# A change to a kernel

A Trainium2 kernel in Tile. Each change is traced through the code before it is run; then its result is given, and at the end why.

## The inputs

From the reference program:

~~~python
kernel_name = 'mk_decoder_preln_d2_seqx_r4_5f9f77'
~~~

The reference program's inputs, by name, type and shape:

~~~text
x: float32 [8, 112, 512]
ctx_2048: float32 [8, 375, 512]
mask_BxS2_ik0: int32 [8, 375]
mask_BxS2_bk0: bool [8, 375]
L0_attn_wq: float32 [512, 512]
L0_attn_bq: float32 [512]
L0_attn_wk: float32 [512, 512]
L0_attn_bk: float32 [512]
L0_attn_wv: float32 [512, 512]
L0_attn_bv: float32 [512]
L0_attn_wo: float32 [512, 512]
L0_attn_bo: float32 [512]
L0_xattn_Wq: float32 [512, 512]
L0_xattn_bq: float32 [512]
L0_xattn_Wk: float32 [512, 512]
L0_xattn_bk: float32 [512]
L0_xattn_Wv: float32 [512, 512]
L0_xattn_bv: float32 [512]
L0_xattn_Wo: float32 [512, 512]
L0_xattn_bo: float32 [512]
L0_xattn_ln_gamma: float32 [512]
L0_xattn_ln_beta: float32 [512]
L0_xattn_residual_scale: float32 []
L0_ffn_ln1_w: float32 [512]
L0_ffn_ln2_w: float32 [512]
L0_ffn_Wq: float32 [512, 4096]
L0_ffn_Wk: float32 [512, 512]
L0_ffn_Wv: float32 [512, 512]
L0_ffn_Wo: float32 [4096, 512]
L0_ffn_Wr: float32 [512, 32]
L0_ffn_expert_bias: float32 [32]
L0_ffn_Wg: float32 [32, 512, 256]
L0_ffn_Wu: float32 [32, 512, 256]
L0_ffn_Wd: float32 [32, 256, 512]
L0_ffn_Wsg: float32 [512, 256]
L0_ffn_Wsu: float32 [512, 256]
L0_ffn_Wsd: float32 [256, 512]
L1_attn_Wq: float32 [512, 512]
L1_attn_Wk: float32 [512, 512]
L1_attn_Wv: float32 [512, 512]
L1_attn_Wo: float32 [512, 512]
L1_attn_learnable_bias: float32 [32, 256]
L1_attn_softmax_offset: float32 [32]
L1_xattn_norm_w: float32 [512]
L1_xattn_wq: float32 [512, 512]
L1_xattn_wk: float32 [512, 512]
L1_xattn_wv: float32 [512, 512]
L1_xattn_wo: float32 [512, 512]
L1_xattn_wg: float32 [512, 512]
L1_ffn_w_gate: float32 [2048, 512]
L1_ffn_w_up: float32 [2048, 512]
L1_ffn_w_down: float32 [512, 2048]
~~~

## The kernel

This version passes the check below. Parts that the changes do not touch are left out, as marked.

~~~python
from contextlib import ExitStack, contextmanager
from functools import partial
from itertools import chain
import numpy as np
import concourse.bass as bass
import concourse.tile as tile
from concourse import mybir
from concourse._compat import with_exitstack
from concourse.masks import make_causal_mask, make_identity
FP = mybir.dt.float32
BF = mybir.dt.bfloat16
U8 = mybir.dt.uint8
# ... lines 13 to 17 left out
P = 128
B, S, D = 8, 112, 512
S2 = 375
NT = B * S
NTT = NT // P
HALF = NT // 2
HB = B // 2
KC = D // P
NKC = 3
KEYS = S2 // NKC
TAIL = 96
EARLY = S2 - TAIL
NEXP, NI, TOPK = 32, 256, 8
# ... lines 31 to 33 left out
NROWS = 4
SLOTS_MIN = 66
SLOTS = -(-NBLK // NWB) * NWB
# ... lines 37 to 40 left out
def decoder(ctx: ExitStack, tc: tile.TileContext, a, out: bass.AP):
# ... lines 42 to 58 left out
    V, A, G, T = (Engine(e) for e in (nc.vector, nc.scalar, nc.gpsimd, nc.tensor))
    @contextmanager
    def in_order():
        Engine.pinned = True
        yield
        Engine.pinned = False
# ... lines 65 to 68 left out
    sm = ctx.enter_context(tc.tile_pool(name="sm", bufs=3))
    rowp = ctx.enter_context(tc.tile_pool(name="rowp", bufs=3))
    work = [None]
    ps = ctx.enter_context(tc.tile_pool(name="ps", bufs=2, space=PSUM))
    @contextmanager
    def phase(name, waits="pool"):
        with tc.tile_pool(name=name, bufs=1, reuse_waits=waits) as stay, tc.tile_pool(
            name=f"{name}w", bufs=2, reuse_waits=waits
# ... lines 77 to 79 left out
    bank = [ps.tile([P, 512], FP, tag=f"bank{i}", name=f"bank{i}", bufs=1) for i in range(8)]
# ... lines 81 to 84 left out
    def mm_ps():
        return bank[turn("mm")]
    def sc_ps():
        return bank[2 + turn("sc")]
    def tp_ps():
        return bank[4 + turn("tp")]
    def o_ps():
        return bank[6:]
    def one_mm_ps():
        return bank[0]
    def sums_ps():
        return bank[1]
    four = bank[2:4] + bank[6:]
    def four_heads(lhs, rhs, m, n):
        for c in range(KC):
            for j in range(4):
                rows = slice(32 * j, 32 * j + 32)
                T.matmul(four[j][:m, c * n : (c + 1) * n], lhs(c)[rows], rhs(c)[rows],
                                 start=True, stop=True)
        return [bank[:m, : KC * n].rearrange("p (c k) -> p c k", c=KC) for bank in four]
# ... lines 105 to 117 left out
    bq0, bk0, bq1, bk1, ln1w, ln2w, normw = (cols[:, 4 * i : 4 * i + 4] for i in range(7))
    shape_consts = const.tile([P, 4 * S + P + 12], FP, tag="shape_consts", name="shape_consts")
    nc.sync.dma_start(shape_consts, a["shape_consts"])
    cos0, sin0, cos1, sin1 = (shape_consts[:, i * S : (i + 1) * S] for i in range(4))
    rot1 = shape_consts[:, 4 * S : 4 * S + P]
    mask4 = shape_consts[:, 4 * S + P : 4 * S + P + 4]
    mask8 = shape_consts[:, 4 * S + P + 4 : 4 * S + P + 12]
    ident = const.tile([P, P], FP, tag="ident", name="ident")
    make_identity(nc, ident)
    causal = const.tile([S, S], FP, tag="causal", name="causal")
    make_causal_mask(nc, causal, NEG)
    eps = {}
    for e in (1e-5, 1e-10, 1e-11):
# ... lines 131 to 160 stand in the diff
    def transpose_tile(hT, src, t, weight=None):
        tp = tp_ps()
        for c in range(KC):
            T.transpose(tp[:, c * P : (c + 1) * P], src[:, c * P : (c + 1) * P], ident)
        dst = hT[:, :, t * P : (t + 1) * P]
        tpv = tp.rearrange("p (c q) -> p c q", c=KC)
        if weight is None:
            A.copy(dst, tpv)
        else:
            V.tensor_tensor(dst, tpv, weight.unsqueeze(2).to_broadcast([P, KC, P]), ALU.mult)
    def normed_rows(bufs=3):
        return rowp.tile([P, D], FP, tag="xn", name="xn", bufs=bufs)
    def layernorm_T(hT, root=rsqrt):
        for t in range(NTT):
            mvr = row_scales(x[t], root)
            xn = normed_rows()
            normed(xn, x[t], mvr)
            transpose_tile(hT, xn, t)
    def new_hT():
        return act.tile([P, KC, NT], FP, tag="hT", name="hT")
    def matmul_k(dst, lhs, rhs, n=KC):
        for k in range(n):
            T.matmul(dst, lhs(k), rhs(k), start=(k == 0), stop=(k == n - 1))
    def project_T(hT, w, c, half):
        pp = mm_ps()
        matmul_k(
            pp[:, :HALF],
            lambda k: w[:, k, c * P : (c + 1) * P],
            lambda k: hT[:, k, half * HALF : (half + 1) * HALF],
        )
        return pp[:, :HALF]
    def project_T_all(dst, hT, w, bias=None):
        for half in range(2):
# ... lines 194 to 207 left out
    def value_tile(rows, nh, dh, tag, chunks=1):
# ... lines 209 to 215 left out
        tp = tp_ps()
        for j in range(4):
            T.transpose(tp[:S, j * S : (j + 1) * S], s[:, j, :], ident[:S, :S])
        pT = work[0].tile([S, 4, S], FP, tag=tag, name=tag, bufs=3)
# ... lines 220 to 243 left out
    def project_rows(hT, w, t, n=KC):
        pp = mm_ps()
        matmul_k(pp, lambda k: hT[:, k, t * P : (t + 1) * P], lambda k: w[:, k, :], n)
        return pp
    def self_values(hT, w, b, va, nh, dh, bias=None):
        pp = mm_ps()
        matmul_k(pp[:S, :], lambda k: hT[:, k, b * S : (b + 1) * S], lambda k: w[:, k, :])
        src = pp[:S, :].rearrange("p (h e) -> p h e", e=dh)
# ... lines 252 to 257 left out
    def normed_exps(scores, scale, less, n):
        probs = []
        for j, sc in enumerate(scores):
            s = work[0].tile([S, KC, n], FP, tag="st", name="st", bufs=9)
            V.scalar_tensor_tensor(s, sc, -scale, less(j), ALU.mult, ALU.subtract)
            probs.append(s)
        for s in probs:
            mx = sm.tile([S, 4], FP, tag="mx", name="mx")
            V.tensor_reduce(mx, s, AX.X, ALU.min)
            for c in range(KC):
                A.activation(s[:, c, :], s[:, c, :], AF.Exp, bias=mx[:, c : c + 1], scale=-1.0)
            den = sm.tile([S, 4], FP, tag="den4", name="den4")
            V.tensor_reduce(den, s, AX.X, ALU.add)
            rec = sm.tile([S, 4], FP, tag="rec4", name="rec4")
            V.reciprocal(rec, den)
            G.tensor_tensor(s, s, rec.unsqueeze(2).to_broadcast([S, 4, n]), ALU.mult)
        return probs
    def turned_probs(s, n):
        tp = tp_ps()
        for c in range(KC):
            T.transpose(tp[:n, c * S : (c + 1) * S], s[:, c, :], ident[:S, :S])
        pT = work[0].tile([n, KC, S], FP, tag="pTt", name="pTt", bufs=6)
        A.copy(pT, tp[:n, : 4 * S].rearrange("p (c q) -> p c q", c=KC))
        return pT
    def averages(oT, b, pTs, va, pv):
        for c in range(KC):
            for j in range(4):
                h = 4 * c + j
                T.matmul(
                    pv[32 * j : 32 * j + 32, c * S : (c + 1) * S],
# ... lines 288 to 293 stand in the diff
            bv = load_row(p0, a["a0_bv"], "bv")
            bo = load_row(p0, a["a0_bo"], "bo")
            hT = new_hT()
            layernorm_T(hT)
            for t in range(NTT):
                G.tensor_tensor(x[t], x[t], bo, ALU.add)
            qT = p0.tile([P, KC, NT], FP, tag="qT", name="qT")
            kT = p0.tile([P, KC, NT], FP, tag="kT", name="kT")
            oT = p0.tile([P, KC, NT], FP, tag="oT", name="oT")
            def project(half):
                for dst, w, bias in ((qT, wq, bq0), (kT, wk_, bk0)):
                    for c in range(KC):
                        pp = project_T(hT, w, c, half)
                        A.activation(dst[:, c, half * HALF : (half + 1) * HALF], pp, AF.Identity,
                                     bias=bias[:, c : c + 1])
                        yield
            def project_out():
                for t in range(NTT):
                    while finished[0] * S < (t + 1) * P:
                        yield
                    V.tensor_tensor(x[t], x[t], project_rows(oT, wo, t), ALU.add)
                    yield
            def values(b):
                va = work[0].tile([S, D], FP, tag="va", name="va")
                pp = mm_ps()
                matmul_k(pp[:S, :], lambda k: hT[:, k, b * S : (b + 1) * S], lambda k: wv[:, k, :])
                V.tensor_tensor(va, pp[:S, :], bv[:S, :], ALU.add)
                return va
# ... lines 322 to 325 left out
            beside = chain(project(1), project_out())
            finished = [0]
            waiting = None
            for b in range(B):
                tok = slice(b * S, (b + 1) * S)
                scores = four_heads(lambda c: qT[:, c, tok], lambda c: kT[:, c, tok], S, S)
                probs = normed_exps(scores, 32.0**-0.5, lambda j: causal4, S)
                va = values(b)
                next(beside)
                if waiting is not None:
                    averages_of(oT, *waiting)
                    finished[0] = b
                next(beside)
                waiting = b, va, probs
            averages_of(oT, *waiting)
# ... lines 341 to 346 left out
        kT = work[0].tile([P, KC, S2], FP, tag="kTx", name="kTx", bufs=1)
# ... lines 348 to 379 left out
    def any_early():
        with tc.tile_pool(name="early", bufs=1) as tmp:
# ... lines 382 to 392 left out
        rows = tmp.tile([KEYS, 1], FP, tag="emr", name="emr")
        V.tensor_reduce(rows, mf.rearrange("p b k -> p (b k)"), AX.X, ALU.add)
        one = tmp.tile([KEYS, 1], FP, tag="emo", name="emo")
        G.memset(one, 1.0)
        pp = sc_ps()
# ... lines 398 to 415 left out
        for half in range(2):
# ... lines 417 to 428 left out
    def l0_cross_attention(early, y):
        wq, wk_, wv, wo = (load_w(a[n], n) for n in ("c0_wq", "c0_wk", "c0_wv", "c0_wo"))
        with phase("c0") as p0:
            qT = p0.tile([P, KC, NT], FP, tag="qT", name="qT")
# ... lines 433 to 440 left out
            def mask_terms(src, rows, n, name):
                mi = p0.tile([rows, n], I32, tag=f"{name}i", name=f"{name}i")
                with nc.allow_non_contiguous_dma(reason="one word of each key"):
                    nc.sync.dma_start(mi, src)
                mf = p0.tile([rows, n], FP, tag=f"{name}f", name=f"{name}f")
                V.tensor_copy(mf, mi)
                V.tensor_scalar(mf, mf, 0.5, None, ALU.is_gt)
                mbias = p0.tile([rows, n], FP, tag=f"{name}b", name=f"{name}b")
                V.tensor_scalar(mbias, mf, -1.0, 50.0, ALU.add, ALU.mult)
                mscale = p0.tile([rows, n], FP, tag=f"{name}s", name=f"{name}s")
# ... lines 451 to 454 left out
            layernorm_T(hT, rsqrt_newton)
            for b in range(B):
                ce = work[0].tile([P, KC, EARLY], FP, tag="cTe", name="cTe", bufs=1)
                nc.sync.dma_start(ce, a["ctxT"][b][:, :, :EARLY])
                V.tensor_reduce(cTt[:, b, :, TAIL : TAIL + 1].rearrange("p c o -> p (c o)"), ce,
                                AX.X, ALU.add)
            for t in range(NTT):
                G.tensor_tensor(x[t], x[t], beta, ALU.add)
# ... lines 463 to 489 stand in the diff
                    block_diagonal(qbd[:, c], qT[:, c, b * S : (b + 1) * S], mask4, 4)
                return qbd
            def outputs(po):
                den = sm.tile([S, 16], FP, tag="den", name="den")
                for d, src in zip(halves(den), sums_of(po, 32, 16)):
                    V.tensor_scalar_mul(d, src, 1.0 + 1e-8)
                rec = sm.tile([S, 16], FP, tag="rec", name="rec")
                V.reciprocal(rec, den)
                return normed_outputs(po, 32, 16, rec)
            def finish(b, po):
                turn_outputs(oT, b, outputs(po), tp_ps())
            def from_last_keys(stay):
                mbias, mscale = mask_terms(
                    a["c0_mask"].rearrange("p (b k) -> p b k", k=NKC)[KEYS - TAIL :, :, NKC - 1],
                    TAIL, B, "mt",
                )
                bvs = stay.tile([TAIL + 1, D], FP, tag="bvs", name="bvs")
# ... lines 507 to 509 left out
                G.memset(far[TAIL:, :], -50.0)
                kT = stay.tile([P, KC, B, TAIL], FP, tag="kTt", name="kTt")
                tail_keys(kT, cTt, wk_, bk1)
                pTs = [stay.tile([TAIL + 1, KC, S], FP, tag=f"pTt{i}", name=f"pTt{i}")
                       for i in range(8)]
                for pT in pTs:
                    A.activation(pT[TAIL:].rearrange("p c q -> p (c q)"), far[TAIL:, :], AF.Exp)
                vas = [stay.tile([TAIL + 1, 16, 33], FP, tag=f"vat{i}", name=f"vat{i}")
                       for i in range(2)]
                for va in vas:
                    G.memset(va[:TAIL, :, 32:33], 1.0)
                    G.memset(va[TAIL:, :, 32:33], float(EARLY))
                po = bank[:2]
                def values(b):
                    va = vas[b % 2]
                    pp = tp_ps()[: TAIL + 1, :]
                    matmul_k(pp, lambda k: cTt[:, b, k, :], lambda k: wv[:, k, :])
                    V.tensor_tensor(
                        va[:, :, :32], pp.rearrange("p (h e) -> p h e", e=32),
                        bvs.rearrange("p (h e) -> p h e", e=32), ALU.add,
                    )
                    return va
                def average(b, va):
                    for j in range(4):
                        pT = pTs[4 * (b % 2) + j]
                        for c in range(KC):
                            h = 4 * c + j
# ... lines 537 to 545 stand in the diff
                    for j, sc in enumerate(scores):
                        pT = pTs[4 * (b % 2) + j][:TAIL]
# ... lines 548 to 567 stand in the diff
                for b in range(B):
                    kT, cT = context_keys(b, wk_, bk1)
                    qbd = queries_by_head(b)
                    va = context_values(cT, wv, bv)
                    po = o_ps()
                    pending = None
                    for c in range(KC):
                        pT = work[0].tile([KEYS, NKC, 4, S], FP, tag="pTx", name="pTx", bufs=1)
                        for kc in range(NKC):
                            i = b * NKC + kc
                            sc = sc_ps()
                            T.matmul(
                                sc[:KEYS, : 4 * S], kT[:, c, kc * KEYS : (kc + 1) * KEYS],
                                qbd[:, c].rearrange("p j q -> p (j q)"), start=True, stop=True,
                            )
                            e = pT[:, kc].rearrange("p j q -> p (j q)")
                            V.tensor_scalar(e, sc[:KEYS, : 4 * S], -lim, lim, ALU.max, ALU.min)
                            A.activation(e, e, AF.Exp, bias=mbias[:, i : i + 1],
                                         scale=mscale[:, i : i + 1])
                        if pending is not None:
                            context_average(po, *pending, va)
# ... lines 589 to 602 stand in the diff
        outer = work[0]
        with tc.If(n < 1) as no_early:
            with tc.tile_pool(name=f"{name}s", bufs=1) as stay, tc.tile_pool(name=f"{name}t", bufs=2) as w:
                work[0] = w
                last_keys(stay)
        with no_early.Else():
            with tc.tile_pool(name=f"{name}a", bufs=2) as w:
                work[0] = w
# ... lines 611 to 619 stand in the diff
        return xn
    def l0_block(yp, y, hT, late):
        weights = tc.dram_tile([NEXP * P, 3 * KC * NI], FP, name="weights")
        accs = [tc.dram_tile([NT + P, D], FP, name=f"acc{i}") for i in range(2)]
        constants = []
        l0_block_attention(y, hT, late, weights,
                           lambda: constants.extend(expert_constants(yp, accs)))
        l0_block_experts(yp, y, weights, accs, constants)
    def rope_halves(dst, pp):
        src = pp.rearrange("p (b q) -> p b q", q=S)
        d = dst.rearrange("p (b q) -> p b q", q=S)
        V.tensor_tensor(d, src, cos0.unsqueeze(1).to_broadcast([P, HB, S]), ALU.mult)
        qs = work[0].tile([P, HB, S], FP, tag="qs", name="qs")
        for lo, hi in ((0, 64), (64, 0)):
            V.tensor_tensor(
                qs[lo : lo + 64], src[hi : hi + 64],
                sin0[lo : lo + 64].unsqueeze(1).to_broadcast([64, HB, S]), ALU.mult,
            )
        G.tensor_tensor(d, d, qs, ALU.add)
    def l0_block_attention(y, hT, late, weights, prepare):
        wk_, wv = load_w(a["f0_wk"], "f0_wk"), load_w(a["f0_wv"], "f0_wv")
        with phase("f0", "tile") as p0:
            kT = p0.tile([P, 4, NT], FP, tag="kT", name="kT")
            def new_queries(hg):
                qT = p0.tile([P, 4, NT], FP, tag="qT", name="qT", bufs=2)
                return qT, load_w(a["f0_wq"][hg], "f0_wq")
            def project_queries(qT, wq, i):
                half, j = i // 4, i % 4
                rope_halves(qT[:, j, half * HALF : (half + 1) * HALF], project_T(hT, wq, j, half))
            qT, wq = new_queries(0)
# ... lines 650 to 662 left out
            def probabilities(hg, qT, b):
                sc = sc_ps()
                tok = slice(b * S, (b + 1) * S)
                for j in range(4):
                    T.matmul(
                        sc[:S, j * S : (j + 1) * S], qT[:, j, tok], kT[:, hg // 2, tok],
                        start=True, stop=True,
                    )
                s = work[0].tile([S, 4, S], FP, tag="s", name="s", bufs=4)
                V.scalar_tensor_tensor(
                    s, sc[:S, : 4 * S].rearrange("p (j q) -> p j q", j=4),
                    128.0**-0.5, causal4, ALU.mult, ALU.add,
                )
                mx = sm.tile([S, 4], FP, tag="mx", name="mx")
                V.tensor_reduce(mx, s, AX.X, ALU.max)
                softmax_exp(s, mx)
                den = sm.tile([S, 4], FP, tag="den", name="den")
                V.tensor_reduce(den, s, AX.X, ALU.add)
                rec = sm.tile([S, 4], FP, tag="rec", name="rec")
                V.reciprocal(rec, den)
                G.tensor_tensor(s, s, rec.unsqueeze(2).to_broadcast([S, 4, S]), ALU.mult)
                return s
            outs = o_ps()
            def average(hg, oT, b, s):
                pT = transpose_probs(s, "pT")
                po = outs[b % 2]
                kv = hg // 2
                T.matmul(
                    po[:, : 4 * S], v[:, b, kv * P : (kv + 1) * P],
                    pT.rearrange("p j q -> p (j q)"), start=True, stop=True,
                )
                A.copy(
                    oT[:, :, b * S : (b + 1) * S], po[:, : 4 * S].rearrange("p (j q) -> p j q", j=4)
                )
            def project_out(oT, wo, t):
                V.tensor_tensor(y[t], y[t], project_rows(oT, wo, t), ALU.add)
# ... lines 699 to 704 left out
            waiting, finished = [], []
            for hg in range(8):
                wo = load_w(a["f0_wo"][hg], "f0_wo")
                oT = p0.tile([P, 4, NT], FP, tag="oT", name="oT", bufs=2)
                if hg < 7:
                    qT_next, wq = new_queries(hg + 1)
                else:
                    prepare()
                for b in range(B):
                    waiting.append((hg, oT, b, probabilities(hg, qT, b)))
                    gather_weights(hg * B + b, waiting[-1][3])
                    if hg < 7:
                        project_queries(qT_next, wq, b)
                    if len(waiting) > 2:
                        average(*waiting.pop(0))
                    if b < NTT:
                        finished.append((oT, wo, b))
                    if len(finished) > LAG:
                        project_out(*finished.pop(0))
                qT = qT_next
            for one in waiting:
                average(*one)
            for one in finished:
                project_out(*one)
    def rmsnorm_rows_T(hT, rows, src, weight):
        for t in range(NTT):
# ... lines 731 to 737 stand in the diff
            transpose_tile(hT, xn, t, weight)
    def expert_constants(pool, accs):
        wr = pool.tile([P, KC, NEXP], FP, tag="wr", name="wr")
        nc.sync.dma_start(wr, a["e0_wr"])
        ebias = pool.tile([P, NEXP], FP, tag="ebias", name="ebias")
        nc.sync.dma_start(ebias, a["e0_bias"].partition_broadcast(P))
        wgus = wp.tile([P, 2, KC, NI], FP, tag="w", name="wgus")
        wds = wp.tile([P, 2, D], FP, tag="w", name="wds")
# ... lines 746 to 749 left out
        G.memset(zero, 0.0)
# ... lines 751 to 753 left out
    def l0_block_experts(yp, y, weights, accs, constants):
        with phase("e0") as p0:
            hrows = tc.dram_tile([NT, D + NEXP], FP, name="hrows")
            wr, ebias, wgus, wds = constants
            def counted(name, rows, n, base, step, mult, dtype=FP):
                c = p0.tile([rows, n], dtype, tag=name, name=name)
                G.iota(c, pattern=[[step, n]], base=base, channel_multiplier=mult,
# ... lines 761 to 776 left out
            before = p0.tile([P, P], BF, tag="before", name="before")
# ... lines 778 to 828 left out
            def fill(n):
                for _ in range(n):
                    next(shared, None)
# ... lines 832 to 872 left out
                end = sm.tile([NEXP, 1], FP, tag="end", name="end")
# ... lines 874 to 970 left out
                tok = p0.tile([P, SLOTS], FP, tag="tok", name="tok")
# ... lines 972 to 981 left out
                wbuf.append(act.tile([P, 3, KC * NI], FP, tag="hT", name="wbh"))
# ... lines 983 to 1062 left out
            odd = yp.tile([P, NTT, D], FP, tag="y", name="odd")
            for t in range(NTT):
                nc.sync.dma_start(odd[:, t, :], accs[1][t * P : (t + 1) * P, :])
                V.tensor_tensor(x[t], x[t], odd[:, t, :], ALU.add)
    def gated(dst, wg, wu, hT, halves=(0, 1)):
        for half in halves:
            tok = slice(half * HALF, (half + 1) * HALF)
            pg, pu = mm_ps(), sc_ps()
            matmul_k(pg[:, :HALF], lambda k: wg[:, k, :], lambda k: hT[:, k, tok])
            matmul_k(pu[:, :HALF], lambda k: wu[:, k, :], lambda k: hT[:, k, tok])
            sg = work[0].tile([P, HALF], FP, tag="sg", name="sg")
            A.activation(sg, pg[:, :HALF], AF.Silu)
            V.tensor_tensor(dst[:, tok], sg, pu[:, :HALF], ALU.mult)
    def l1_self_attention():
        wq, wk_, wv, wo = (load_w(a[n], n) for n in ("a1_wq", "a1_wk", "a1_wv", "a1_wo"))
        with phase("a1") as p0:
            flip = p0.tile([S, S], FP, tag="flip", name="flip")
            G.memset(flip, 0.0)
            G.affine_select(
                out=flip, in_=flip, compare_op=ALU.not_equal, fill=1.0, base=1 - S,
                pattern=[[1, S]], channel_multiplier=1,
            )
# ... lines 1085 to 1091 stand in the diff
                )
                pp = sc_ps()
                T.matmul(pp[:S, : 4 * S], flip, rows.rearrange("p h k -> p (h k)"),
                         start=True, stop=True)
                V.tensor_copy(
                    dist[:, 4 * i : 4 * i + 4, :].rearrange("p h k -> p (h k)"), pp[:S, : 4 * S]
                )
            off_in = p0.tile([S, 32], FP, tag="off_in", name="off_in")
            nc.sync.dma_start(off_in, a["a1_off"].partition_broadcast(S))
            off = p0.tile([S, 2, 4, KC], FP, tag="off", name="off")
            V.tensor_copy(off, off_in.rearrange("p (c j i) -> p i j c", c=KC, j=4))
            less_off = off_in.rearrange("p (i j c) -> p i j c", i=2, j=4)
            V.tensor_scalar_mul(less_off, off, -1.0)
            parity = p0.tile([P, 2], FP, tag="parity", name="parity")
            V.tensor_reduce(parity, mask8.rearrange("p (j i) -> p i j", i=2), AX.X, ALU.add)
            vas = [[p0.tile([S, 16, 2, 16], FP, tag=f"va{n}{i}", name=f"va{n}{i}")
                    for i in range(2)] for n in range(2)]
            for va in vas:
                for i in range(2):
                    G.memset(va[i][:, :, 1 - i, :], 0.0)
            hT = new_hT()
            layernorm_T(hT)
# ... lines 1114 to 1228 stand in the diff
            gate = [p0.tile([P, D], FP, tag=f"g{t}", name=f"g{t}") for t in range(NTT)]
            cTt = tail_contexts(p0)
            mask = p0.tile([S, B, S2], U8, tag="mask", name="mask")
            nc.sync.dma_start(
                mask.rearrange("p b k -> p (b k)"), a["c1_mask"].partition_broadcast(S)
# ... lines 1234 to 1246 stand in the diff
            qT = p0.tile([P, KC, NT], FP, tag="qT", name="qT")
            oT = p0.tile([P, KC, NT], FP, tag="oT", name="oT")
            project_T_all(qT, hT, wq)
            def mask_of(b, lo, tag):
                mbias = work[0].tile([S, S2 - lo], FP, tag=tag, name=tag, bufs=2 if lo else 1)
                V.tensor_copy(mbias, mask[:, b, lo:])
                some = sm.tile([S, 1], FP, tag="some", name="some")
# ... lines 1254 to 1256 left out
            def finish(b, po, some):
                rec = sm.tile([S, 16], FP, tag="rec", name="rec")
# ... lines 1259 to 1261 left out
                attention_out(oT, b, po, 32, 16, rec)
            def from_last_keys(stay):
                kT = stay.tile([P, KC, B, TAIL], FP, tag="kTt", name="kTt")
                tail_keys(kT, cTt, wk_, None)
                waiting = None
                for b in range(B):
                    mbias, some = mask_of(b, EARLY, "mbt")
                    scores = four_heads(lambda c: qT[:, c, b * S : (b + 1) * S],
                                        lambda c: kT[:, c, b, :], S, TAIL)
                    less = mbias.unsqueeze(1).to_broadcast([S, KC, TAIL])
                    probs = normed_exps(scores, 32.0**-0.5, lambda j: less, TAIL)
                    if waiting is not None:
                        average(*waiting)
# ... lines 1275 to 1278 left out
                    waiting = b, va, probs
                average(*waiting)
            def average(b, va, probs):
                averages(oT, b, [turned_probs(s, TAIL) for s in probs], va, sums_ps())
# ... lines 1283 to 1289 left out
                    def probabilities(c):
                        s = work[0].tile([S, 4, S2], FP, tag="sx", name="sx")
                        for j in range(4):
                            rows = slice(32 * j, 32 * j + 32)
                            sc = sc_ps()
                            T.matmul(
                                sc[:S, :S2], qT[rows, c, tok], kT[rows, c, :], start=True, stop=True
                            )
                            V.scalar_tensor_tensor(
                                s[:, j, :], sc[:S, :S2], 32.0**-0.5, mbias, ALU.mult, ALU.add
                            )
                        mx = sm.tile([S, 4], FP, tag="mx", name="mx")
                        V.tensor_reduce(mx, s, AX.X, ALU.max)
                        softmax_exp(s, mx)
                        return c, s
                    def average(c, s):
                        pT = work[0].tile([KEYS, NKC, 4, S], FP, tag="pTx", name="pTx")
                        for kc in range(NKC):
                            tp = tp_ps()
                            for j in range(4):
                                T.transpose(
                                    tp[:KEYS, j * S : (j + 1) * S],
                                    s[:, j, kc * KEYS : (kc + 1) * KEYS], ident[:S, :S],
                                )
                            A.copy(pT[:, kc], tp[:KEYS, : 4 * S].rearrange("p (j q) -> p j q", j=4))
                        context_average(po, c, pT, va)
# ... lines 1316 to 1346 left out
    with tc.tile_pool(name="y", bufs=1) as yp:
# ... lines 1348 to 1368 left out
    cos1, sin1 = np.tile(c, (16, 1)), np.tile(s, (16, 1))
# ... lines 1370 to 1396 left out
    for n, src in (("wq", "Wq"), ("wk", "Wk"), ("wv", "Wv"), ("wo", "Wo")):
# ... lines 1398 to 1410 left out
    for n, src in (("wg", "Wg"), ("wu", "Wu"), ("wd", "Wd")):
# ... lines 1412 to 1420 left out
    for n, src in (("wg", "w_gate"), ("wu", "w_up")):
# ... lines 1422 to 1439 left out
~~~

## The check

Each version is built for the chip and then run in the instruction-level simulator with its race detector on. The run must end, and the outputs must be finite and agree with the reference within bounds. A version can fail by a data race, a semaphore race, a deadlock, NaN or inf, wrong values, a read of memory that it has not written, or a refusal by the build. The simulator fills memory that was never written with NaN and refuses most reads of bytes that still belong to an earlier tile. Tile gives a tile its slot at its first write; tiles of one tag take their slots in the order in which the code first writes them, while other ready work may be reordered; a deadlock over slots is found when the kernel is built.

## Change 1, to the kernel above

~~~diff
--- before.py
+++ after.py
@@ -131,30 +131,33 @@
         eps[e] = const.tile([P, 1], FP, tag=f"eps{e}", name="eps")
         G.memset(eps[e], e)
     causal4 = causal.unsqueeze(1).to_broadcast([S, 4, S])
-    def rsqrt(dst, src, add, gain=1.0):
-        A.activation(dst, src, AF.Sqrt, bias=eps[add], scale=gain)
+    def rsqrt(dst, src, *terms):
+        for i, (gain, add) in enumerate(terms):
+            A.activation(dst[:, i : i + 1], src, AF.Sqrt, bias=eps[add], scale=gain)
         V.reciprocal(dst, dst)
-    def rsqrt_newton(dst, src, add, gain=1.0):
-        v = sm.tile([P, 1], FP, tag="nv", name="nv", bufs=4)
-        G.tensor_scalar(v, src, gain, add, ALU.mult, ALU.add)
+    ONCE = (1.0, 1e-5)
+    def twice(add):
+        return 1.0 + add, {1e-5: 1e-10, 1e-6: 1e-11}[add]
+    def rsqrt_newton(dst, src, *terms):
+        n = len(terms)
+        v = sm.tile([P, n], FP, tag=f"nv{n}", name="nv", bufs=4)
+        for i, (gain, add) in enumerate(terms):
+            G.tensor_scalar(v[:, i : i + 1], src, gain, add, ALU.mult, ALU.add)
         G.tensor_scalar(dst.bitcast(I32), v.bitcast(I32), -0.5, float(0x5F3759DF),
                         ALU.mult, ALU.add)
         for _ in range(3):
-            e = sm.tile([P, 1], FP, tag="ne", name="ne", bufs=4)
+            e = sm.tile([P, n], FP, tag=f"ne{n}", name="ne", bufs=4)
             G.tensor_tensor(e, dst, dst, ALU.mult)
             G.tensor_tensor(e, e, v, ALU.mult)
             G.tensor_scalar(e, e, -0.5, 1.5, ALU.mult, ALU.add)
             G.tensor_tensor(dst, dst, e, ALU.mult)
-    def row_scales(src, root=rsqrt):
+    def row_scales(src, root=rsqrt, terms=(ONCE,)):
         st = sm.tile([P, 6], FP, tag="bn", name="bn")
         V.bn_stats(st, src)
         mvr = sm.tile([P, 4], FP, tag="mvr", name="mvr", bufs=8)
         V.bn_aggr(mvr[:, :2], st)
-        root(mvr[:, 2:3], mvr[:, 1:2], 1e-5)
+        root(mvr[:, 2 : 2 + len(terms)], mvr[:, 1:2], *terms)
         return mvr
-    def twice_normed_scale(mvr, add, root=rsqrt):
-        root(mvr[:, 3:4], mvr[:, 1:2], {1e-5: 1e-10, 1e-6: 1e-11}[add], 1.0 + add)
-        return mvr[:, 3:4]
     def normed(dst, src, mvr, scale=None):
         V.tensor_scalar(dst, src, mvr[:, 0:1], mvr[:, 2:3] if scale is None else scale,
                         ALU.subtract, ALU.mult)
@@ -288,6 +291,12 @@
                     va[:, 32 * h : 32 * h + 32], pTs[j][:, c, :], start=True, stop=True,
                 )
         A.copy(oT[:, :, b * S : (b + 1) * S], pv[:, : KC * S].rearrange("p (c q) -> p c q", c=KC))
+    def all_of(pieces):
+        while True:
+            try:
+                next(pieces)
+            except StopIteration as end:
+                return end.value
     def l0_self_attention():
         wq, wk_, wv, wo = (load_w(a[n], n) for n in ("a0_wq", "a0_wk", "a0_wv", "a0_wo"))
         with phase("a0") as p0:
@@ -463,27 +472,22 @@
             oT = p0.tile([P, KC, NT], FP, tag="oT", name="oT")
             project_T_all(qT, hT, wq, bq1)
             hT = new_hT()
-            def project_out(t, pp, root):
+            def project_out(t, bank, root):
+                pp = bank()
                 matmul_k(pp, lambda k: oT[:, k, t * P : (t + 1) * P], lambda k: wo[:, k, :])
                 d = work[0].tile([P, D], FP, tag="d", name="d")
                 V.scalar_tensor_tensor(d, pp, rs, bo, ALU.mult, ALU.add)
                 mvr = row_scales(d, root)
+                yield
                 V.scalar_tensor_tensor(d, d, mvr[:, 0:1], gamma, ALU.subtract, ALU.mult)
                 V.scalar_tensor_tensor(x[t], d, mvr[:, 2:3], x[t], ALU.mult, ALU.add)
-            def finished_tiles():
-                rows = [None] * NTT
-                for t in range(LATE + 1):
-                    while finished[0] * S < (t + 1) * P and t < LATE:
-                        yield
-                    if t < LATE:
-                        project_out(t, tp_ps(), rsqrt_newton)
-                        rows[t] = block_norm(y, t, rsqrt_newton)
-                        yield
-                    if t > 0:
-                        transpose_tile(hT, rows[t - 1], t - 1, ln1w)
-                        yield
-            finished = [0]
-            LATE = 5
+                return (yield from block_norm(y, t, root))
+            def early_tile(t):
+                xn = yield from project_out(t, tp_ps, rsqrt_newton)
+                yield
+                transpose_tile(hT, xn, t, ln1w)
+                yield
+            LATE = 4
             def queries_by_head(b):
                 qbd = work[0].tile([P, KC, 4, S], FP, tag="kbd", name="qbd", bufs=1)
                 for c in range(KC):
@@ -537,9 +541,11 @@
                             T.matmul(po[h // 8][:S, h % 8 * 33 : h % 8 * 33 + 33], pT[:, c, :],
                                      va[:, h, :], start=True, stop=True)
                     return b, outputs(po)
-                beside = finished_tiles()
-                finished[0] = 0
                 waiting = turning = None
+                tiles = [early_tile(t) for t in range(LATE)]
+                def go_on(t):
+                    if 0 <= t < LATE:
+                        next(tiles[t], None)
                 for b in range(B):
                     scores = four_heads(lambda c: kT[:, c, b, :],
                                         lambda c: qT[:, c, b * S : (b + 1) * S], TAIL, S)
@@ -548,20 +554,21 @@
                         V.tensor_scalar(pT, sc, -lim, lim, ALU.max, ALU.min)
                         A.activation(pT, pT, AF.Exp, bias=mbias[:, b : b + 1],
                                      scale=mscale[:, b : b + 1])
+                    go_on(b - 5)
                     va = values(b)
                     if turning is not None:
                         turn_outputs(oT, *turning, tp_ps())
-                        finished[0] = b - 1
                         turning = None
-                    next(beside)
+                    go_on(b - 5)
+                    go_on(b - 4)
                     if waiting is not None:
                         turning = average(*waiting)
+                    go_on(b - 3)
                     waiting = b, va
-                    next(beside)
                 turn_outputs(oT, *turning, tp_ps())
                 turning = average(*waiting)
-                for _ in beside:
-                    pass
+                go_on(LATE - 1)
+                go_on(LATE - 1)
                 turn_outputs(oT, *turning, tp_ps())
             def from_all_keys():
                 mbias, mscale = mask_terms(a["c0_mask"], KEYS, B * NKC, "ma")
@@ -589,14 +596,11 @@
                         pending = c, pT
                     context_average(po, *pending, va)
                     finish(b, po)
-                finished[0] = B
-                for _ in finished_tiles():
-                    pass
+                for t in range(LATE):
+                    for _ in early_tile(t):
+                        pass
             by_early(early, "c0", from_last_keys, from_all_keys)
-            late = []
-            for t in range(LATE, NTT):
-                project_out(t, mm_ps(), rsqrt)
-                late.append((block_norm(y, t, rsqrt), t))
+            late = [(all_of(project_out(t, mm_ps, rsqrt)), t) for t in range(LATE, NTT)]
         return hT, late
     def by_early(early, name, last_keys, all_keys):
         n = nc.values_load(early[0:1, 0:1], min_val=0, max_val=B * S2)
@@ -611,9 +615,10 @@
                 all_keys()
         work[0] = outer
     def block_norm(y, t, root):
-        mvr = row_scales(x[t], root)
+        mvr = row_scales(x[t], root, (ONCE, twice(1e-5)))
+        yield
         xn = normed_rows()
-        normed(xn, x[t], mvr, twice_normed_scale(mvr, 1e-5, root))
+        normed(xn, x[t], mvr, mvr[:, 3:4])
         shift = sm.tile([P, 1], FP, tag="shift", name="shift", bufs=8)
         V.tensor_scalar(shift, mvr[:, 0:1], mvr[:, 2:3], -1.0, ALU.mult, ALU.mult)
         A.activation(y[t], x[t], AF.Identity, bias=shift, scale=mvr[:, 2:3])
@@ -731,7 +736,7 @@
             sq = sc_ps()
             c = sm.tile([P, 2], FP, tag="rms", name="rms", bufs=8)
             A.activation(sq, src[t], AF.Square, scale=D**-0.5, accum_out=c[:, 0:1])
-            rsqrt(c[:, 1:2], c[:, 0:1], 1e-5)
+            rsqrt(c[:, 1:2], c[:, 0:1], ONCE)
             xn = normed_rows()
             V.tensor_scalar_mul(xn, src[t], c[:, 1:2])
             nc.sync.dma_start(rows[t * P : (t + 1) * P, :D], xn)
@@ -1085,7 +1090,7 @@
             dist = p0.tile([S, 32, S], FP, tag="dist", name="dist")
             src = a["a1_bias"]
             for i in range(8):
-                rows = work[0].tile([S, 4, S], FP, tag="rows", name="rows")
+                rows = work[0].tile([P, 4, S], FP, tag="raw", name="rows")[:S]
                 nc.sync.dma_start(
                     rows, bass.AP(src.tensor, src.offset + 4 * i * (2 * S - 1),
                                   [[1, S], [2 * S - 1, 4], [1, S]])
@@ -1114,115 +1119,151 @@
             qT = p0.tile([P, KC, NT], FP, tag="qT", name="qT")
             kT = p0.tile([P, KC, NT], FP, tag="kT", name="kT")
             oT = p0.tile([P, KC, NT], FP, tag="oT", name="oT")
-            def project(half):
-                for dst, w in ((qT, wq), (kT, wk_)):
-                    for c in range(KC):
-                        raw = work[0].tile([P, HALF], FP, tag="raw", name="raw")
-                        A.copy(raw, project_T(hT, w, c, half))
-                        yield
-                        pr = mm_ps()
-                        T.matmul(pr[:, :HALF], rot1, raw, start=True, stop=True)
-                        qs = work[0].tile([P, HB, S], FP, tag="qs", name="qs")
-                        V.tensor_tensor(
-                            qs, pr[:, :HALF].rearrange("p (b q) -> p b q", q=S),
-                            sin1.unsqueeze(1).to_broadcast([P, HB, S]), ALU.mult,
-                        )
-                        qc = work[0].tile([P, HB, S], FP, tag="qc", name="qc")
-                        G.tensor_tensor(
-                            qc, raw.rearrange("p (b q) -> p b q", q=S),
-                            cos1.unsqueeze(1).to_broadcast([P, HB, S]), ALU.mult,
-                        )
-                        d = dst[:, c, half * HALF : (half + 1) * HALF]
-                        V.tensor_tensor(d.rearrange("p (b q) -> p b q", q=S), qc, qs, ALU.add)
-                        yield
-            def project_out():
-                for t in range(NTT):
-                    while finished[0] * S < (t + 1) * P:
-                        yield
-                    V.tensor_tensor(x[t], x[t], project_rows(oT, wo, t), ALU.add)
-                    yield
-            def values(b):
-                pp = mm_ps()
-                matmul_k(pp[:S, :], lambda k: hT[:, k, b * S : (b + 1) * S], lambda k: wv[:, k, :])
-                src = pp[:S, :].rearrange("p (h i e) -> p h i e", i=2, e=16)
-                for i in range(2):
-                    A.copy(vas[b % 2][i][:, :, i, :], src[:, :, i, :])
-            def probabilities(b, i):
-                tok = slice(b * S, (b + 1) * S)
-                q = work[0].tile([P, KC, S], FP, tag=f"q{i}", name=f"q{i}")
-                mask = parity[:, i : i + 1]
-                if i == 0:
-                    A.mul(q, qT[:, :, tok], mask)
-                else:
-                    G.tensor_scalar(q, qT[:, :, tok], mask, None, ALU.mult)
-                scores = four_heads(lambda c: q[:, c, :], lambda c: kT[:, c, tok], S, S)
+            def project(dst, w, c, half, bank=mm_ps):
+                raw = work[0].tile([P, HALF], FP, tag="raw", name="raw")
+                pp = bank()
+                matmul_k(pp[:, :HALF], lambda k: w[:, k, c * P : (c + 1) * P],
+                         lambda k: hT[:, k, half * HALF : (half + 1) * HALF])
+                yield
+                A.copy(raw, pp[:, :HALF])
+                yield
+                pr = bank()
+                T.matmul(pr[:, :HALF], rot1, raw, start=True, stop=True)
+                qc = work[0].tile([P, HB, S], FP, tag="qc", name="qc", bufs=1)
+                G.tensor_tensor(
+                    qc, raw.rearrange("p (b q) -> p b q", q=S),
+                    cos1.unsqueeze(1).to_broadcast([P, HB, S]), ALU.mult,
+                )
+                yield
+                qs = work[0].tile([P, HB, S], FP, tag="qs", name="qs", bufs=1)
+                V.tensor_tensor(
+                    qs, pr[:, :HALF].rearrange("p (b q) -> p b q", q=S),
+                    sin1.unsqueeze(1).to_broadcast([P, HB, S]), ALU.mult,
+                )
+                yield
+                d = dst[:, c, half * HALF : (half + 1) * HALF]
+                V.tensor_tensor(d.rearrange("p (b q) -> p b q", q=S), qc, qs, ALU.add)
+                yield
+            def project_out(t):
+                pp = one_mm_ps()
+                matmul_k(pp, lambda k: oT[:, k, t * P : (t + 1) * P], lambda k: wo[:, k, :])
+                yield
+                V.tensor_tensor(x[t], x[t], pp, ALU.add)
+                yield
+            STEPS = 2 * B
+            queries, scores, probs, minima, sinks, turned = {}, {}, {}, {}, {}, {}
+            def mask_queries(n):
+                b, i = divmod(n, 2)
+                queries[n] = work[0].tile([P, KC, S], FP, tag=f"q{i}", name=f"q{i}", bufs=1)
+                G.tensor_scalar(queries[n], qT[:, :, b * S : (b + 1) * S], parity[:, i : i + 1],
+                                None, ALU.mult)
+            def take_scores(n):
+                b, q = n // 2, queries.pop(n)
+                scores[n] = four_heads(lambda c: q[:, c, :],
+                                       lambda c: kT[:, c, b * S : (b + 1) * S], S, S)
+            def add_biases(n):
+                probs[n] = []
+                for j, sc in enumerate(scores.pop(n)):
+                    s = work[0].tile([S, KC, S], FP, tag="st", name="st", bufs=11)
+                    V.scalar_tensor_tensor(s, sc, -(16.0**-0.5), dist[:, 2 * j + n % 2 :: 8, :],
+                                           ALU.mult, ALU.subtract)
+                    probs[n].append(s)
+            def find_minima(n):
                 mn = sm.tile([S, 4, KC], FP, tag="mxs", name="mxs")
-                probs = []
-                for j, sc in enumerate(scores):
-                    s = work[0].tile([S, KC, S], FP, tag="st", name="st", bufs=9)
-                    V.scalar_tensor_tensor(s, sc, -(16.0**-0.5), dist[:, 2 * j + i :: 8, :],
-                                           ALU.mult, ALU.subtract)
-                    probs.append(s)
-                for j, s in enumerate(probs):
+                for j, s in enumerate(probs[n]):
                     V.tensor_reduce(mn[:, j, :], s, AX.X, ALU.min)
-                V.tensor_tensor(mn, mn, less_off[:, i], ALU.min)
-                sink = sm.tile([S, 4, KC], FP, tag="sink", name="sink")
-                V.tensor_tensor(sink, mn, off[:, i], ALU.add)
-                A.activation(sink, sink, AF.Exp)
+                V.tensor_tensor(mn, mn, less_off[:, n % 2], ALU.min)
+                sinks[n] = sm.tile([S, 4, KC], FP, tag="sink", name="sink")
+                V.tensor_tensor(sinks[n], mn, off[:, n % 2], ALU.add)
+                minima[n] = mn
+            def exps(n, j):
+                if j == 0:
+                    A.activation(sinks[n], sinks[n], AF.Exp)
+                s = probs[n][j]
+                for c in range(KC):
+                    A.activation(s[:, c, :], s[:, c, :], AF.Exp, bias=minima[n][:, j, c : c + 1],
+                                 scale=-1.0)
+            def divide(n):
                 den = sm.tile([S, 4, KC], FP, tag="den", name="den")
-                for j, s in enumerate(probs):
-                    for c in range(KC):
-                        A.activation(s[:, c, :], s[:, c, :], AF.Exp, bias=mn[:, j, c : c + 1],
-                                     scale=-1.0)
+                for j, s in enumerate(probs[n]):
                     V.tensor_reduce(den[:, j, :], s, AX.X, ALU.add)
-                V.tensor_tensor(den, den, sink, ALU.add)
+                V.tensor_tensor(den, den, sinks[n], ALU.add)
                 rec = sm.tile([S, 4, KC], FP, tag="rec", name="rec")
                 V.reciprocal(rec, den)
-                for j, s in enumerate(probs):
+                for j, s in enumerate(probs[n]):
                     G.tensor_tensor(s, s, rec[:, j, :].unsqueeze(2).to_broadcast([S, KC, S]),
                                     ALU.mult)
-                return probs
-            def turned_probs(s):
-                tp = tp_ps()
+            def turn_probs(n, j):
+                tp, s = tp_ps(), probs[n][j]
                 for c in range(KC):
                     T.transpose(tp[:S, c * S : (c + 1) * S], s[:, c, :], ident[:S, :S])
-                pT = work[0].tile([S, KC, S], FP, tag="pT", name="pT", bufs=10)
+                pT = work[0].tile([S, KC, S], FP, tag="pT", name="pT", bufs=12)
                 A.copy(pT, tp[:S, : 4 * S].rearrange("p (c q) -> p c q", c=KC))
-                return pT
-            def average(b, pTs):
-                pv = tp_ps()
+                turned.setdefault(n // 2, []).append(pT)
+            def values(b, h):
+                pp, ns = sums_ps(), slice(h * D // 2, (h + 1) * D // 2)
+                matmul_k(pp[:S, ns], lambda k: hT[:, k, b * S : (b + 1) * S],
+                         lambda k: wv[:, k, ns])
+                if h == 1:
+                    src = pp[:S, :].rearrange("p (h i e) -> p h i e", i=2, e=16)
+                    yield
+                    for i in range(2):
+                        A.copy(vas[b % 2][i][:, :, i, :], src[:, :, i, :])
+                yield
+            def average(b):
+                pTs, pv = turned.pop(b), tp_ps()
                 for c in range(KC):
                     for i in range(2):
                         for j in range(4):
                             va = vas[b % 2][i][:, 4 * c + j].rearrange("p i e -> p (i e)")
                             T.matmul(pv[32 * j : 32 * j + 32, c * S : (c + 1) * S], va,
-                                     pTs[i][j][:, c, :], start=(i == 0), stop=(i == 1))
+                                     pTs[4 * i + j][:, c, :], start=(i == 0), stop=(i == 1))
+                yield
                 A.copy(oT[:, :, b * S : (b + 1) * S],
                        pv[:, : KC * S].rearrange("p (c q) -> p c q", c=KC))
-            for _ in project(0):
+                yield
+            chunks = [(dst, w, c) for dst, w in ((qT, wq), (kT, wk_)) for c in range(KC)]
+            for one in chunks:
+                for _ in project(*one, 0):
+                    pass
+            for _ in project(*chunks[0], 1):
                 pass
-            beside = chain(project(1), project_out())
-            finished = [0]
-            def fill(n):
-                for _ in range(n):
-                    next(beside, None)
-            last = None
-            for b in range(B + 1):
-                now, pTs = [], []
-                for i in range(2):
-                    if b < B:
-                        now.append(probabilities(b, i))
-                    fill(1)
-                    if last is not None:
-                        pTs.append([turned_probs(s) for s in last[i]])
-                        if i == 1:
-                            average(b - 1, pTs)
-                            finished[0] = b
-                    fill(1)
-                if b < B:
-                    values(b)
-                last = now
-            fill(2 * NTT)
+            mask_queries(0)
+            with in_order():
+                beside = []
+                def advance():
+                    for one in list(beside):
+                        if next(one, "done") == "done":
+                            beside.remove(one)
+                for n in range(STEPS + 4):
+                    if n < STEPS:
+                        take_scores(n)
+                        add_biases(n)
+                    if n + 1 < STEPS:
+                        mask_queries(n + 1)
+                    b, odd = divmod(n - 4, 2)
+                    if 0 <= b < B and not odd:
+                        beside.append(average(b))
+                    if n < 7:
+                        beside.append(project(*chunks[n + 1], 1, one_mm_ps))
+                    for t in range(NTT):
+                        if odd and b >= 0 and (b + 1) * S >= (t + 1) * P > b * S:
+                            beside.append(project_out(t))
+                    if n < STEPS:
+                        beside.append(values(n // 2, n % 2))
+                    for j in range(4):
+                        if 0 <= n - 1 < STEPS:
+                            exps(n - 1, j)
+                        advance()
+                        if 0 <= n - 2 < STEPS:
+                            turn_probs(n - 2, j)
+                    if n < STEPS:
+                        find_minima(n)
+                    advance()
+                    if 0 <= n - 1 < STEPS:
+                        divide(n - 1)
+                while beside:
+                    advance()
     def l1_cross_attention(early):
         wg, wq, wk_, wv, wo = (load_w(a[n], n) for n in ("c1_wg", "c1_wq", "c1_wk", "c1_wv", "c1_wo"))
         with phase("c1") as p0:
@@ -1234,13 +1275,9 @@
             )
             hT = new_hT()
             for t in range(NTT):
-                st = sm.tile([P, 6], FP, tag="bn", name="bn")
-                V.bn_stats(st, x[t])
-                mvr = sm.tile([P, 4], FP, tag="mvr", name="mvr", bufs=8)
-                V.bn_aggr(mvr[:, :2], st)
-                scale = twice_normed_scale(mvr, 1e-6, rsqrt_newton)
+                mvr = row_scales(x[t], rsqrt_newton, (twice(1e-6),))
                 xn = normed_rows()
-                normed(xn, x[t], mvr, scale)
+                normed(xn, x[t], mvr)
                 transpose_tile(hT, xn, t, normw)
             for t in range(NTT):
                 A.activation(gate[t], project_rows(hT, wg, t), AF.Sigmoid)
~~~

### Trace

**1. Hunks in order.**
- `rsqrt`, `rsqrt_newton` and `row_scales` take `(gain, add)` terms and fill 1 or 2 columns of `mvr`. Tags `nv`, `ne` become `nv1/nv2`, `ne1/ne2`. `twice_normed_scale` goes.
- `all_of` drains a generator and returns its value.
- In c0, `project_out` and `early_tile` become generators and `LATE` goes 5 to 4. The c0 loop advances tiles with `go_on`. `from_all_keys` and `late` are rewritten.
- `block_norm` becomes a generator with one root call for two columns.
- `rmsnorm_rows_T` passes `ONCE`.
- In a1, `rows` moves to tag `raw`.
- The a1 loop becomes a 20-step software pipeline under `in_order()`. It uses banks 0, 1, 4, 5 and `four`. `st` goes 9 to 11, `pT` 10 to 12, and `q0`, `q1`, `qc`, `qs` get one buffer.
- In c1, `row_scales` takes `(twice(1e-6),)` and the scale moves to column 2.

**2. Root functions.** `ONCE` is gain 1.0, add 1e-5. `twice(1e-5)` is (1.00001, 1e-10) and `twice(1e-6)` is (1.000001, 1e-11), the same pairs as the removed call. The keys 1e-5, 1e-10 and 1e-11 all exist in `eps`. With two terms `dst` is `mvr[:, 2:4]`; each Sqrt fills a column before the reciprocal of both. In the Newton form `v` has both columns written before its bitcast read, and `src` is column 1, outside `dst`. In c1, one term fills column 2 and `normed` defaults to `mvr[:, 2:3]`. In `block_norm`, column 3 goes to `normed` and column 2 to `shift` and `y`. All reads have writers. Growth in `sm` is eight slots of 8 bytes before padding, so no sum is needed.

**3. c0 generator pieces.** `early_tile` splits into A (matmul, `d`, statistics), B (update of `x[t]`, second statistics), C (`xn`, `y`), D (transpose), with a yield after each. Calls for tile t: `go_on(b - 3)` at b=t+3 gives A; `go_on(b - 4)` at b=t+4 gives B; the two `go_on(b - 5)` at b=t+5 give C and D. Tile 0 runs at b=3, 4, 5. Tile 2 has A at 5, B at 6, C and D at 7. Tile 3 has A at 6, B at 7, and the two `go_on(LATE - 1)` after the loop give C and D. No piece is skipped.

**4. Does piece A read `oT` before it is written?** Iteration b turns batch b-2 before `go_on(b - 3)`. Tile t=b-3 thus sees batches 0..t+1, which is (t+2)·112 columns against (t+1)·128 needed: 224/128, 336/256, 448/384, 560/512. All suffice. Late tiles 4..6 come after `by_early`, when all eight batches are turned. Closed by the order of `turn_outputs` and `go_on`.

**5. Slots in c0.** `d` of tile t lives from the end of b=t+3 to the middle of b=t+4, before the next A, so two slots serve. At most two or three `mvr` are live of 8. `late` now holds three `xn` (t=4, 5, 6) where it held two; tag `xn` has `bufs=3`, so all three fit. Their transposes lie in left-out lines of `l0_block_attention`. Tiles 0..3 already in `hT` cover 512 columns, enough for half 0 (448). Whether hidden code touches batch 4 before the late transposes is not printed.

**6. `all_of` and returns.** `return (yield from block_norm(...))` passes `xn` out through `end.value`, and `late` gets `(xn, t)` as before. Inside `project_out` the parameter `bank` shadows the list, and only `bank()` is called. No printed line still uses `finished` in c0.

**7. a1 table rows.** `tile([P, 4, S], tag="raw")[:S]` is 448 fp32, equal to `HALF`. DMA and matmul use the 112-row view. Nothing reads rows 112..127 of it.

**8. a1 project timing.** There are five yields and five `advance()` calls per step. A chunk appended at step n runs matmul, raw copy, rotation with `qc`, `qs`, and sum within that step. Chunk 0 of half 1 precedes the loop; chunks 1..7 run at n=0..6. The first reader of half 1 is `mask_queries(8)` at n=7, and `take_scores(8)` follows at n=8. Both come after. Bank 0 holds only this chunk: `project_out` first starts at n=7 (b=1: 224≥128>112, t=0), after the last chunk finished in n=6.

**9. a1 averages.** `turn_probs(n - 2)` fills `turned[b]` at steps 2b+2 and 2b+3, eight entries in order i=0 then i=1, matching `pTs[4 * i + j]`. `average(b)` starts at n=2b+4. Its `pv` is copied one `advance()` later, with at most one `tp_ps()` between, which is the other bank of 4 and 5. `oT` is ready in that step; `project_out` is appended at 2b+5. By b: 1→t0, 2→t1, 3→t2, 4→t3, 5→t4, 6→t5, 7→t6 (896≥896>784), at n=19, the last of 20 steps. `while beside` drains the rest.

**10. a1 values in bank 1.** n even writes columns 0:256, n odd columns 256:512. By the Trainium skill's PSUM page, the second `start` clears bits of the bank, not data, and the first group is already complete, so its sums survive. The copies come at the second `advance()` of the odd step 2b+1, before the next `values`. `average(b)` reads `vas[b % 2]` at 2b+4 and the rewrite is at 2b+5. In `average`, each (c, j) pair finishes i=0 then i=1 before the next c starts in that quadrant.

**11. Does `st` with 11 slots deadlock?** At `add_biases(n)`, eight tiles of n-1 and n-2 are live and four are added: 12 against 11. The fourth write on V waits for the transposes of `turn_probs(n - 2, 0)`, which stand later in the code. What do those need? G's division in `divide(n - 2)` at step n-1; a tp bank last copied by A at step n-1; and the T work before them: `take_scores(n)` (banks read by `add_biases(n - 1)`) and the first `advance()` matmuls (bank 0 last read by V in an earlier step, bank 1 by A earlier, `pT` and `oT` earlier). None needs a V instruction behind the blocked one. There is no cycle if `in_order` holds each engine to its own order. The body of `Engine` is left out; separate `Engine(e)` objects fit that reading.

**12. Other pinned slots.** `pT`: eight live when `average(b)` issues, and the four new ones bring it to 12, so none waits. `q0/q1`: `mask_queries(n + 1)` reuses the slot read by `take_scores(n - 1)`. `qc`: V reads it at piece 5, the next G write comes a step later. `mxs` and `sink` have at most two live of 3. `minima` are found at step n and used by `exps` at n+1.

**13. Space in a1.** `st` and `pT` add 3584 bytes each. `qc`, `qs`, `q0`, `q1` give back 1792 each and `rows` 3584. The net falls by 3584 bytes.

**14. Operands.** GpSimd touches only SBUF (`queries`, `qc`, `s`). PSUM reads are on V and A, with one PSUM tensor input each. Every `row_scales` target is inside the four columns.

**15. Weighing.** No fault is found on the printed lines. The riskiest access is the twelfth live `st` tile against 11 slots; it closes on `turn_probs(n - 2, 0)` depending only on work of step n-1 and earlier V work. Residual risk lies in the left-out use of `late` with three tiles and in the hidden pinning code. A pass is forecast.

Verdict before the run: it passes the check (chance of passing: 84 in 100).

### Result

The version passed the check.

## Why change 1 passed

A near version read memory that it had not written, or went out of bounds:

~~~text
RuntimeError: Attempt to read data for sbuf tensor hT_1616 (id: 299) accessed memory that's potentially conflicting with
  - hT_1340 (line 183, id: 240)
~~~

From that version to this one:

~~~diff
--- before.py
+++ after.py
@@ -485,9 +485,8 @@
             def early_tile(t):
                 xn = yield from project_out(t, tp_ps, rsqrt_newton)
+                yield
                 transpose_tile(hT, xn, t, ln1w)
                 yield
             LATE = 4
-            finished = [0]
-            LATE = 5
             def queries_by_head(b):
                 qbd = work[0].tile([P, KC, 4, S], FP, tag="kbd", name="qbd", bufs=1)
@@ -556,4 +555,5 @@
                         A.activation(pT, pT, AF.Exp, bias=mbias[:, b : b + 1],
                                      scale=mscale[:, b : b + 1])
+                    go_on(b - 5)
                     va = values(b)
                     if turning is not None:
@@ -568,4 +568,5 @@
                 turn_outputs(oT, *turning, tp_ps())
                 turning = average(*waiting)
+                go_on(LATE - 1)
                 go_on(LATE - 1)
                 turn_outputs(oT, *turning, tp_ps())
~~~

The easiest place to break is the count of `go_on` calls against the yields of `early_tile`. Each tile has four pieces: product and statistics, update of `x[t]`, `xn` and `y[t]`, then `transpose_tile(hT, xn, t, ln1w)`. Tile t gets one call at b=t+3, one at t+4 and two at t+5. Tile 3 would need b=8, so the two `go_on(LATE - 1)` after the loop supply its last pieces. `late` then starts at `LATE` = 4, so every tile has one owner.

The near version left `LATE = 5` standing after `LATE = 4`. Its tiles had three pieces, the transpose sharing the third. Tile 3 ran pieces at b=6 and b=7, and its third needed b=8. The single final `go_on(LATE - 1)` went to tile 4, giving it only its second piece. `late` began at 5. Columns 384 to 639 of `hT` were therefore never written in the `from_last_keys` branch. The message says that a read of `hT_1616` met bytes of the earlier tile `hT_1340`; these columns are the likely ones, since it names no range.

The deciding rule, that most reads of bytes that still belong to an earlier tile are refused, comes from the check's terms and the message. The piece counts come from the code.

On a chip. No chip run of this version is shown, and a pass in the simulator leaves that open.

The trace in hindsight. The forecast was right. Step 3 decided it: it counted four pieces per tile and found the last two of tile 3 after the loop; step 4 matched them with finished batches of `oT`. One statement is false. Step 15 says `turn_probs(n - 2, 0)` depends "only on work of step n-1 and earlier V work"; on the TensorE queue `take_scores(n)` and the first `advance()` matmuls of step n stand before it, as step 11 lists. Steps 5 and 11 rested on left-out lines, the use of `late` and the body of `Engine`. The pass settles for this build that three `xn` in `late` and the twelfth `st` write against 11 slots cause no deadlock.

To carry over. When work is split into generators advanced by hand, count for each index the yields against the calls, after-loop calls included, and check that the last assignment of the limit gives every index exactly one owner.
